# A change to a kernel

A Trainium2 kernel in Tile. Each change is traced through the code before it is run; then its result is given, and at the end why.

## The inputs

From the reference program:

~~~python
kernel_name = 'mk_gnn_resnorm_d2_gnn_r16_2f83c0'
~~~

The reference program's inputs, by name, type and shape:

~~~text
x: float32 [2500, 128]
src: int32 [82500]
dst: int32 [82500]
edge_attr_100: float32 [82500, 100]
edge_weight: float32 [82500]
L0_gnn_mlp_w1: float32 [6, 100, 128]
L0_gnn_mlp_b1: float32 [6, 128]
L0_gnn_mlp_w2: float32 [6, 128, 128]
L0_gnn_mlp_b2: float32 [6, 128]
L0_gnn_conv_w1: float32 [6, 128, 128]
L0_gnn_conv_w2: float32 [6, 128, 128]
L0_gnn_conv_b2: float32 [6, 128]
L0_gnn_lin_w: float32 [6, 128, 128]
L0_gnn_lin_b: float32 [6, 128]
L1_gnn_W1: float32 [3, 128, 128]
L1_gnn_b1: float32 [3, 128]
L1_gnn_W2: float32 [3, 128, 128]
L1_gnn_b2: float32 [3, 128]
L1_gnn_eps: float32 [3]
~~~

## The kernel

This version passes the check below. Parts that the changes do not touch are left out, as marked.

~~~python
import math
from contextlib import ExitStack
import numpy as np
import concourse.bass as bass
import concourse.tile as tile
from concourse import mybir
F32 = mybir.dt.float32
F16 = mybir.dt.float16
F8 = mybir.dt.float8e4
I32 = mybir.dt.int32
AF = mybir.ActivationFunctionType
OP = mybir.AluOpType
AX = mybir.AxisListType
PSUM = bass.MemoryType.PSUM
DRAM = bass.MemoryType.DRAM
N, E, D, G = 2500, 82500, 128, 100
L0, L1 = 6, 3
W = 125
NB = N // W
NE = 645
NTL = 68
NSP = 14
NW = NB + NSP
NG = 5
CAP = 128
R = 104
NS = NB * NW * 128
# ... lines 28 to 30 left out
EAS, W1S, W2S, XS, H1S = 2.0 ** 13, 2.0 ** 8, 64.0, 4.0, 16.0
# ... lines 32 to 42 left out
GROUPS = [g for d in range(0, NB, 2) for g in groups_of_pair(d)]
NP = len(GROUPS)
CHUNKS = [list(range(c, min(NP, c + 3))) for c in range(0, NP, 3)]
NC = len(CHUNKS)
TILES = [x for g in GROUPS for x in g]
# ... lines 48 to 53 stand in the diff
    return 512 * len(t_groups(c)) + 4 * W * len(CHUNKS[c])
def spill_ranges():
    mean = np.full((NB, NB), 72.3)
    var = np.full((NB, NB), 200.0)
    mean[np.arange(NB), np.arange(NB)], var[np.arange(NB), np.arange(NB)] = 197.0, 400.0
    total = NSP * 128
    lo, hi = np.zeros((NB, NB), int), np.zeros((NB, NB), int)
    for d in range(NB):
        for s in range(NB):
            if s < NB // 2:
                a, va, b, vb = mean[d, :s].sum(), var[d, :s].sum(), mean[d, :s + 1].sum(), var[d, :s + 1].sum()
            else:
                a, va = total - mean[d, s:].sum(), var[d, s:].sum()
                b, vb = total - mean[d, s + 1:].sum(), var[d, s + 1:].sum()
            lo[d, s] = max(0, math.floor((a - 3.5 * va ** 0.5) / 128))
            hi[d, s] = min(NSP, math.ceil((b + 3.5 * vb ** 0.5) / 128))
    return lo, hi
LO, HI = spill_ranges()
BLOCKS = {(d, m): [s for s in range(NB) if LO[d, s] <= m < HI[d, s]] for d in range(NB) for m in range(NSP)}
SPW = max(len(b) for b in BLOCKS.values()) * W + 3
def source_end(d, k):
    return W * (BLOCKS[d, k - NB][-1] + 1)
REST = 128
SEQ = [(p, b) for p in range(9) for b in range(5)] + [(REST, b) for b in range(5)]
SEQ += [(p, b) for p in range(9, 128) for b in range(5)]
def edges_of(x):
    p, b = x
# ... lines 81 to 90 stand in the diff
def tables():
    t = np.stack([LO, HI]).reshape(1, 2, NB * NB) * 128.0
    return np.broadcast_to(t, (128, 2, NB * NB)).astype(np.float32).reshape(128, 2 * NB * NB)
def spread():
    e = np.arange(128 * NE)
    return (e + (NW * 128 - E // NB) * np.minimum(e // (E // NB), NB - 1)).astype(np.float32).reshape(128, NE)
def tile_bases():
    t = [W * k if k < NB else W * BLOCKS[d, k - NB][0] for d, k in TILES]
    return np.broadcast_to(np.array(t, np.float32), (128, len(t))).copy()
def adjacency_steps():
    steps = {}
    for d in range(NB):
        for q in range(NG):
            need = [AT[d, 4 * q + 3]]
            need += [AT[d, NB + m] for m in range(NSP) if any(s // 4 == q for s in BLOCKS[d, m])]
            steps.setdefault(max(need) // 4, []).append((d, q))
# ... lines 107 to 112 stand in the diff
        for d, q in dq:
            used[d, q] = p + LAG
    spl = [x for x in TILES if x[1] >= NB]
    sp = tr = 0
    for i, (d, k) in enumerate(spl):
        last = max(used[d, s // 4] for s in BLOCKS[d, k - NB])
        sp = max(sp, sum(1 for x in spl[i:] if AT[x] // 4 <= last))
    bg = [p for p in range(NP) if not is_spill(p)]
    for i, p in enumerate(bg):
# ... lines 122 to 127 stand in the diff
        self.ctx, self.tc, self.nc, self.a, self.out = ctx, tc, tc.nc, a, out
        self.layers = L0
        self.dram = ctx.enter_context(tc.tile_pool(name="dram", bufs=1, space=DRAM))
        self.consts = ctx.enter_context(tc.tile_pool(name="consts", bufs=1))
    def ap(self, t, offset, dims):
        return bass.AP(tensor=t.tensor, offset=t.offset + offset, ap=[list(d) for d in dims])
    def const_tiles(self):
# ... lines 135 to 140 left out
        self.ident = c.tile([128, 128], F16, name="ident")
        nc.vector.tensor_scalar(self.ident, ij, 0.0, None, op0=OP.is_equal)
# ... lines 143 to 149 left out
        self.cols16 = c.tile([128, SPW], F16, name="cols16")
        nc.gpsimd.iota(self.cols16, pattern=[[1, SPW]], base=1, channel_multiplier=0,
                       allow_small_or_imprecise_dtypes=True)
        self.flags = c.tile([128, 32], F32, name="flags")
        nc.vector.memset(self.flags, 0.0)
        self.n_flags = 0
# ... lines 156 to 168 stand in the diff
        eng.dma_start(t[127:128, :E - 127 * NE], self.ap(x, 127 * NE, [[NE, 1], [1, E - 127 * NE]]))
    def load_rows(self, pool, x, dt, name):
        nc = self.nc
# ... lines 172 to 177 left out
    def cosine(self, ang, ln, hpi):
        nc, V = self.nc, self.nc.vector
        V.tensor_scalar(ang, ln, 0.0, CUTOFF, op0=OP.max, op1=OP.min)
        nc.scalar.activation(ang, ang, AF.Sin, bias=hpi, scale=-math.pi / CUTOFF)
        V.tensor_scalar(ang, ang, 1.0, 0.5, op0=OP.add, op1=OP.mult)
        V.scalar_tensor_tensor(ang, ln, CUTOFF, ang, op0=OP.is_le, op1=OP.mult)
        V.scalar_tensor_tensor(ang, ln, 0.0, ang, op0=OP.is_ge, op1=OP.mult)
    def prep(self):
        nc, tc, a, ctx = self.nc, self.tc, self.a, self.ctx
        V = nc.vector
        self.first = ExitStack()
        mp = self.first.enter_context(tc.tile_pool(name="slots", bufs=1, side="right"))
# ... lines 190 to 200 stand in the diff
        ln = pre.tile([128, NE], F32, name="ln")
        V.memset(dst_i[96:, n1:], N - 1)
        V.memset(src_i[96:, n1:], NB * W + W // 2)
# ... lines 204 to 207 left out
        tabs = pre.tile([128, 2, NB * NB], F32, name="tabs")
        nc.sync.dma_start(tabs.rearrange("p a d -> p (a d)"), a["tables"])
        even = pre.tile([128, NE], F32, name="even")
        nc.sync.dma_start(even, a["spread"])
        self.const_tiles()
        nc.gpsimd.memset(self.zero, 0.0)
        self.load_weights(pre)
        for k in range(4):
# ... lines 216 to 222 stand in the diff
            self.scatter_chunk()
    def _slots(self, pre, pp, src_i, dst_i, ln, tabs, even):
        nc, V, P = self.nc, self.nc.vector, self.nc.gpsimd
        nn = NB * NB
        def flat(name, dt=F32):
            return pre.tile([128, NE], dt, name=name)
        def wide(name):
            t = pp.tile([128, 2, 512], F32, name=name)
            return t, t.rearrange("p a b -> p (a b)")[:, :NE]
        parts = ((0, 512), (512, NE))
        ang, cut = flat("ang"), flat("cut")
        hpi = pre.tile([128, 1], F32, name="hpi")
        V.memset(hpi, math.pi / 2)
        P.tensor_scalar(ang, ln, 0.0, CUTOFF, op0=OP.max, op1=OP.min)
        nc.scalar.activation(ang, ang, AF.Sin, bias=hpi, scale=-math.pi / CUTOFF)
# ... lines 238 to 242 left out
        db, sb, rel, key, keep = flat("db"), flat("sb", F16), flat("rel", F16), flat("key", F16), flat("keep", F16)
        V.tensor_scalar(tmp, dst_i, -62.0, 1.0 / W, op0=OP.add, op1=OP.mult)
        V.tensor_scalar(db, tmp, MAGIC, MAGIC, op0=OP.add, op1=OP.subtract)
# ... lines 246 to 248 left out
        V.tensor_scalar(sb, tmp2, MAGIC, MAGIC, op0=OP.add, op1=OP.subtract)
        V.scalar_tensor_tensor(key, rel, 32.0, sb, op0=OP.mult, op1=OP.add)
        ind = pre.tile([128, NB, NE], F16, name="ind")
        tall = pre.tile([128, NB], F32, name="tall")
        tot = pre.tile([128, NB], F32, name="tot")
        for s in range(NB):
# ... lines 255 to 258 left out
            V.tensor_scalar(junk, key, float(s), None, op0=OP.is_equal, op1=OP.add, accum_out=tot[:, s:s + 1])
        eno, dist = flat("eno"), flat("dist")
        P.iota(eno, pattern=[[1, NE]], base=0, channel_multiplier=NE, allow_small_or_imprecise_dtypes=True)
        V.scalar_tensor_tensor(dist, db, -float(E // NB), eno, op0=OP.mult, op1=OP.add)
        V.memset(keep[:, 0:1], 1.0)
        V.tensor_tensor(keep[:, 1:], rel[:, 1:], rel[:, :NE - 1], op=OP.is_equal)
        here = pre.tile([128, 3, NB], F32, name="here")
# ... lines 266 to 272 left out
        def dview(r):
            return here[:, r, :, None].to_broadcast([128, NB, NB])
        def cells(name):
            t = pre.tile([128, NB, NB], F32, name=name)
            return t, t.rearrange("p d s -> p (d s)")
        hp, hflat = cells("hp")
        h2, _ = cells("h2")
        V.tensor_tensor(h2, dview(0), tot[:, None, :].to_broadcast([128, NB, NB]), op=OP.mult)
        V.tensor_tensor(tot, tall, tot, op=OP.subtract)
        V.tensor_tensor(hp, dview(1), tot[:, None, :].to_broadcast([128, NB, NB]), op=OP.mult)
        V.tensor_tensor(hp, hp, h2, op=OP.add)
        cnt = pp.tile([128, 512], F32, name="cnt")
        pfx = pp.tile([128, 512], F32, name="pfx")
        nc.tensor.matmul(pfx[:, :nn], self.upper, hflat, start=True, stop=True)
        nc.tensor.matmul(cnt[:, :nn], self.onesf, hflat, start=True, stop=True)
        pview = pfx[:, :nn].rearrange("p (d s) -> p d s", d=NB)
        init = pre.tile([128, NB], F32, name="init")
# ... lines 290 to 296 stand in the diff
        nc.scalar.activation(junk, rel, AF.Square, bias=-0.5, accum_out=f_span)
        nc.scalar.activation(junk, dist, AF.Relu, bias=-float(E // NB + SLACK - 1), accum_out=f_dist)
        base, away = flat("base"), flat("away")
        nc.scalar.activation(away, db, AF.Copy, scale=float(NW * 128), bias=float(NB * 128 - CAP - 1))
        nc.scalar.activation(base, sb, AF.Copy, scale=128.0, bias=float(CAP - NB * 128))
# ... lines 302 to 307 left out
        gap = pre.tile([128, NB, 1], F32, name="gap")
        half = NB // 2
        lut = pre.tile([128, 2, NB], F32, name="lut")
        diag = pre.tile([128, 2, NB, 128], F16, name="diag")
        _, prank = wide("prank")
        _, pspill = wide("pspill")
        _, pdiff = wide("pdiff")
        full = float(NSP * 128)
        def spills():
            yield lambda: V.tensor_scalar(overf, cnt[:, :nn], float(-CAP), 0.0, op0=OP.add, op1=OP.max)
            yield lambda: V.tensor_tensor_scan(topf, resetf, overf, 0.0, op0=OP.mult, op1=OP.add)
            yield lambda: V.tensor_scalar(gap, top[:, :, NB - 1:], -1.0, full, op0=OP.mult, op1=OP.add)
            yield lambda: V.tensor_reduce(f_over, gap.rearrange("p d o -> p (d o)"), axis=AX.X, op=OP.min)
            yield lambda: V.tensor_tensor(top[:, :, half:], top[:, :, half:], gap.to_broadcast([128, NB, half]), op=OP.add)
            yield lambda: V.tensor_tensor(offf, topf, overf, op=OP.subtract)
            for r in range(2):
                yield lambda r=r: V.tensor_tensor(h2, off, dview(r), op=OP.mult)
                yield lambda r=r: V.tensor_reduce(lut[:, r], h2.rearrange("p d s -> p s d"), axis=AX.X, op=OP.add)
# ... lines 326 to 331 stand in the diff
        def marks():
            for s in range(NB):
                for r in range(2):
                    nc.scalar.activation(diag[:, r, s, :], self.ident, AF.Copy, scale=lut[:, r, s:s + 1])
        for f in spills():
            f()
        bad = pre.tile([128, 2], F32, name="bad")
        pos = flat("pos")
        place = [(r, s) for s in range(NB) for r in range(2)]
        for s in range(NB):
            scan = pre.tile([128, NE], F16, name="scan", bufs=4)
            own = pre.tile([128, NE], F16, name="own", bufs=4)
# ... lines 344 to 349 left out
            if s == 12:
                V.tensor_reduce(f_range, tabs[:, 0], axis=AX.X, op=OP.max)
                V.tensor_scalar(f_span, f_span, -0.25 * NE, None, op0=OP.add)
                V.tensor_scalar(f_order, f_order, -1.0, float(NE - 1), op0=OP.mult, op1=OP.add)
                V.tensor_reduce(bad[:, 0:1], self.flags[:, :self.n_flags], axis=AX.X, op=OP.max)
                pb = pp.tile([128, 512], F32, name="cnt")
                nc.tensor.matmul(pb[:, 0:1], self.onesf, bad[:, 0:1], start=True, stop=True)
            if s == 14:
                V.tensor_scalar(bad[:, 0:1], pb[:, 0:1], 0.0, None, op0=OP.is_gt)
                V.tensor_scalar(bad[:, 1:2], pb[:, 0:1], 0.0, None, op0=OP.is_le)
                nc.scalar.activation(even, even, AF.Copy, scale=bad[:, 0:1])
                nc.scalar.activation(base, base, AF.Copy, scale=bad[:, 1:2])
# ... lines 362 to 374 left out
            for lo, hi in parts:
                nc.tensor.matmul(prank[:, lo:hi], self.ident, own[:, lo:hi], start=(s == 0), stop=(s == NB - 1))
        self.to_columns(pp, ang, self.meta[:, :, 2], nc.scalar.copy)
        V.scalar_tensor_tensor(pos, prank, CAP + 1.0, base, op0=OP.is_lt, op1=OP.mult)
        V.scalar_tensor_tensor(tmp, prank, bad[:, 1:2], away, op0=OP.mult, op1=OP.add)
        V.tensor_tensor(pos, pos, tmp, op=OP.add)
        self.to_columns(pp, pos, self.posq, V.tensor_copy)
    def to_columns(self, pp, t, out, copy):
# ... lines 383 to 389 left out
        copy(out[:, 640:NE], t[:, 640:NE])
    def load_weights(self, p):
        nc, c, a = self.nc, self.consts, self.a
# ... lines 393 to 401 stand in the diff
        self.w2f = p.tile([128, L0, D], F32, name="w2f")
# ... lines 403 to 427 stand in the diff
                    nc.tensor.transpose(t[:, j * W:(j + 1) * W], self.xr[b][:, j, :], self.identf[:W, :W])
                V.tensor_copy(self.hT[:, 4 * b * W:4 * (b + 1) * W], t[:, :4 * W])
            tb = pp.tile([128, 2, L0], F32, name="tb")
            for k in range(2):
                nc.tensor.transpose(tb[:, k], bc[:, k], self.identf[:L0, :L0])
            V.tensor_copy(self.cb, tb)
            aw = p.tile([G + 1, L0, D], F32, name="aw")
# ... lines 435 to 437 left out
            V.tensor_scalar(co, co, float(G), EA_MAX - 1.0, op0=OP.is_lt, op1=OP.mult)
# ... lines 439 to 441 left out
            for b, lo, hi in ((0, 0, 512), (1, 512, L0 * D)):
                nc.tensor.matmul(sw[:, b, :hi - lo], co[:G + 1], awf[:, lo:hi], start=True, stop=True)
                V.tensor_reduce(self.flag(), sw[:, b, :hi - lo], axis=AX.X, op=OP.max)
                fl = self.flags[:, self.n_flags - 1:self.n_flags]
                V.tensor_scalar(fl, fl, PRE_MAX, None, op0=OP.is_ge)
# ... lines 447 to 453 stand in the diff
            V.scalar_tensor_tensor(b2f, b2f, W2S, hi, op0=OP.mult, op1=OP.subtract)
            h1 = p.tile([2, L0, D], F32, name="b2d")
            V.tensor_tensor(h1, hi, b2f, op=OP.subtract)
            V.scalar_tensor_tensor(self.b2[:2], h1, self.identf[:2, 0:1], b2f, op0=OP.mult, op1=OP.add)
    def bank(self, kind, shape=None, dt=F32):
        tags = self.banks[kind]
        n = self.turn.get(tags, 0)
        self.turn[tags] = n + 1
        return self.ps.tile(shape or [128, 512], dt, name=f"ps_{tags[n % len(tags)]}", tag=tags[n % len(tags)])
    def open_main(self):
        nc, tc, c, ctx, V = self.nc, self.tc, self.consts, self.ctx, self.nc.vector
        self.C = c.tile([128, 4 * NP], F32, name="C")
        self.idx = c.tile([128, NB * NSP], I32, name="idx")
        self.xtab = [self.dram.tile([N, D], F32, name=f"xtab{i}") for i in range(2)]
        self.eaD = self.dram.tile([NP, 104, 1024], F16, name="eaD")
        self.STD = self.dram.tile([NC, 128, max(st_len(c) for c in range(NC))], F8, name="STD")
        self.AD = self.dram.tile([NB, 128, NB * W], F16, name="AD")
# ... lines 471 to 474 left out
        self.st = self.edge.enter_context(tc.tile_pool(name="stream", bufs=2))
        self.wk = self.edge.enter_context(tc.tile_pool(name="work", bufs=2))
        self.p0 = self.first.enter_context(tc.tile_pool(name="first", bufs=2, side="right"))
        self.bases = self.p0.tile([128, 4 * NP], F32, name="bases", bufs=1)
# ... lines 479 to 481 left out
        self.banks = {"pre": ("b0",), "w": ("b2", "b3"), "g": ("b4",), "nd": ("b5",), "agg": ("b6",), "tp": ("b1", "b7")}
        self.groups = [(l, p) for l in range(self.layers) for p in range(NP)]
        self.info = {}
        self.xs = {}
        self.xready = set()
        self.later = {}
    def make_x(self, l, b):
        nc, V = self.nc, self.nc.vector
# ... lines 490 to 500 stand in the diff
        V.tensor_tensor(xl, x32f, xh, op=OP.subtract)
        self.xs[l, b] = (xh, xl)
        for lo, hi in ((0, 112), (112, W)):
            nc.sync.dma_start(self.ap(self.xtab[l % 2], (4 * b * W + lo) * D, [[D, hi - lo], [W * D, 4], [1, D]]), x32[lo:hi])
        self.xready.add((l, b))
    def load_edges(self, k):
        nc, er = self.nc, self.er[k % 4]
        if 5 * k >= len(SEQ):
            return
        p, _ = SEQ[5 * k]
        ea = self.a["ea"]
        if p == REST:
            nc.sync.dma_start(er[:127, :, :G], self.ap(ea, 640 * G, [[NE * G, 127], [G, 5], [1, G]]))
        elif p < 127:
            nc.sync.dma_start(er[:, :, :G], self.ap(ea, p * NE * G, [[G, 128], [128 * G, 5], [1, G]]))
        else:
            n = edges_of((p, 4))
            nc.sync.dma_start(er[:, :4, :G], self.ap(ea, p * NE * G, [[G, 128], [128 * G, 4], [1, G]]))
            nc.sync.dma_start(er[:n, 4, :G], self.ap(ea, (p * NE + 512) * G, [[G, n], [1, G]]))
    def scatter_chunk(self):
        nc, tc = self.nc, self.tc
        k, b = divmod(self.scattered, 5)
        x = SEQ[self.scattered]
        o = 5 * x[0]
        self.scattered += 1
        er, n = self.er[k % 4], edges_of(x)
# ... lines 527 to 536 stand in the diff
    def prep_load(self, c):
        nc = self.nc
        while self.scattered < bound(GROUPS[CHUNKS[c][-1]][-1][0]):
            self.scatter_chunk()
        rw = self.p0.tile([128, 12, R], F32, name="rw", bufs=2)
        for j, p in enumerate(CHUNKS[c]):
            g = GROUPS[p]
            for i, n in ((0, 4),) if g[0][0] == g[3][0] else ((0, 2), (2, 2)):
                s0 = g[i][0] * NW + g[i][1]
                ld = nc.sync.dma_start(rw[:, 4 * j + i:4 * j + i + n, :],
                                       self.ap(self.rows, s0 * 128 * R, [[R, 128], [128 * R, n], [1, R]]))
                self.tc.add_to_no_dep_group("rows", ld.ins)
        self.rw[c] = rw
    def prep_cols(self, c):
        nc, V = self.nc, self.nc.vector
        rw = self.rw[c]
        n = 4 * len(CHUNKS[c])
        o = 4 * CHUNKS[c][0]
        lo = self.p0.tile([128, 3, 12], F32, name="loc", bufs=3)
        V.scalar_tensor_tensor(lo[:, 0, :n], rw[:, :n, G + 1], EAS, self.bases[:, o:o + n], op0=OP.mult, op1=OP.subtract)
        nc.scalar.activation(self.C[:, o:o + n], rw[:, :n, G + 3], AF.Copy)
        a = 0
        while a < n:
# ... lines 560 to 563 left out
            V.tensor_scalar(lo[:, 1, a:b], rw[:, a:b, G + 2], EAS, float(-W * d), op0=OP.mult, op1=OP.add)
            a = b
        for j, p in enumerate(CHUNKS[c]):
# ... lines 567 to 570 left out
        self.loc[c] = lo
        self.ew[c] = self.st.tile([104, 3, 2, 512], F16, name="ew", bufs=3)
        self.ST[c] = self.st.tile([128, self.stw], F8, name="ST", bufs=6)
    def views(self, l, p):
        c = p // 3
        ST = self.ST[l * NC + c]
        tg = t_groups(c)
        s0 = 512 * len(tg) + 4 * W * (p % 3)
        S = ST[:, s0:s0 + 4 * W].rearrange("p (k n) -> p k n", k=4)
# ... lines 580 to 591 left out
        self.pt[p] = t
    def prep_halves(self, p):
        nc, V = self.nc, self.nc.vector
        c, j = divmod(p, 3)
        ew, t = self.ew[c], self.pt.pop(p)
        nc.scalar.activation(ew[:, j, 0, :], t[:104], AF.Copy, scale=EAS)
        V.scalar_tensor_tensor(ew[:, j, 1, :], t[:104], EAS, ew[:, j, 0, :], op0=OP.mult, op1=OP.subtract)
        n = len(CHUNKS[c])
        if j == n - 1:
            nc.sync.dma_start(self.ap(self.eaD, 3 * c * 104 * 1024, [[1024, 104], [104 * 1024, n], [1, 1024]]),
                              ew[:, :n].rearrange("p a b c -> p a (b c)"))
    def prep_marks(self, p):
        V = self.nc.vector
        c, j = divmod(p, 3)
        lo = self.loc[c]
        _, S = self.views(0, p)
        for i in range(4):
            V.tensor_scalar(S[:, i, :], self.cols16[:, :W], lo[:, 1, 4 * j + i:4 * j + i + 1], None,
                            op0=OP.is_equal, saturate=False)
        if not is_spill(p):
            self.tr[p] = self.p0.tile([128, 4, 128], F16, name="tr", bufs=RING_TR)
        for i, (d, k) in enumerate(GROUPS[p]):
            if k < NB:
                r, n = self.tr[p][:, i, :], 128
            else:
                self.sp[d, k] = self.p0.tile([128, SPW], F16, name="sp", bufs=RING_SP)
                n = W * len(BLOCKS[d, k - NB]) + 3
                r = self.sp[d, k][:, :n]
            V.tensor_scalar(r, self.cols16[:, :n], lo[:, 0, 4 * j + i:4 * j + i + 1], None, op0=OP.is_equal)
    def prep_turn(self, p):
        nc = self.nc
        c = p // 3
        if not is_spill(p):
            T, _ = self.views(0, p)
            t = self.bank("tp", [128, 4, 128], F16)
# ... lines 627 to 634 stand in the diff
    def adjacency(self, d, q):
        nc = self.nc
        p = self.bank("tp")
        for b in range(4):
            s = 4 * q + b
            o = AT[d, s]
            mm = [(self.tr[o // 4][:, b, :], o)]
            for m in range(LO[d, s], HI[d, s]):
                x = (s - BLOCKS[d, m][0]) * W
                mm.append((self.sp[d, NB + m][:, x:x + 128], AT[d, NB + m]))
            for i, (t, o) in enumerate(mm):
                nc.tensor.matmul(p[:, b * W:(b + 1) * W], t, self.views(0, o // 4)[1][:, o % 4, :],
                                 start=(i == 0), stop=(i == len(mm) - 1))
        st = self.p0.tile([128, 4 * W], F16, name="ast", bufs=2)
        nc.scalar.activation(st, p[:, :4 * W], AF.Copy)
        nc.sync.dma_start(self.ap(self.AD, d * 128 * NB * W + q * 4 * W, [[NB * W, 128], [1, 4 * W]]), st)
    def load_chunk(self, l, c):
        nc = self.nc
        n = len(CHUNKS[c])
        ew = self.st.tile([104, 3, 2, 512], F16, name="ew", bufs=3)
        nc.sync.dma_start(ew[:, :n].rearrange("p a b c -> p a (b c)"),
                          self.ap(self.eaD, 3 * c * 104 * 1024, [[1024, 104], [104 * 1024, n], [1, 1024]]))
        ST = self.st.tile([128, self.stw], F8, name="ST", bufs=6)
        nc.sync.dma_start(ST[:, :st_len(c)], self.STD[c][:, :st_len(c)])
        self.ew[l * NC + c], self.ST[l * NC + c] = ew, ST
    def end_of(self, p):
# ... lines 661 to 667 stand in the diff
        for i in range(4):
            m = self.spill_at[p] + i
            nc.gpsimd.indirect_dma_start(
                out=G4[:, i, :], out_offset=None, in_=self.xtab[l % 2][:self.end_of(p), :],
                in_offset=bass.IndirectOffsetOnAxis(ap=self.idx[:, m:m + 1], axis=0))
        self.info[t]["G"] = G4
    def sA(self, t):
        nc = self.nc
        l, g = self.groups[t]
        ew = self.ew[l * NC + g // 3]
        p = self.bank("pre")
        for i, (a, b) in enumerate(((0, 0), (0, 1), (1, 0))):
            nc.tensor.matmul(p, self.w1[:, a, l, :], ew[:G + 1, g % 3, b, :], start=(i == 0), stop=(i == 2))
        self.info[t]["pre"] = p
    def sB(self, t):
# ... lines 683 to 685 left out
        nc.scalar.activation(e, f["pre"], AF.Exp, scale=1.0 / (EAS * W1S))
        f["e"] = e
    def sB2(self, t):
# ... lines 689 to 691 left out
        f["hh"] = self.wk.tile([128, 512], F16, name="hh", bufs=6)
        nc.scalar.activation(f["h"], f["e"], AF.Ln, bias=0.5, scale=0.5)
        nc.scalar.activation(f["hh"], f["e"], AF.Ln, bias=0.5, scale=0.5)
    def sC(self, t):
        f = self.info[t]
        f["hl"] = self.wk.tile([128, 512], F16, name="hl", bufs=4)
# ... lines 698 to 701 left out
    def sD(self, t):
# ... lines 703 to 705 left out
        w = self.bank("w")
        nc.tensor.matmul(w, self.ones16, self.b2[:, l, None, :].to_broadcast([128, 4, D]), start=True, stop=False)
# ... lines 708 to 714 left out
        if not is_spill(g):
            q = GROUPS[g][0][1] // 4
            p = self.bank("g")
            xh, xl = self.xs[l, q]
            T, _ = self.views(l, g)
            for j in range(4):
# ... lines 721 to 726 stand in the diff
        _, g = self.groups[t]
        f = self.info[t]
        gc = self.wk.tile([128, 4, D], F32, name="gc")
        V.tensor_tensor(gc, f["G"], self.C[:, 4 * g:4 * g + 4, None].to_broadcast([128, 4, D]), op=OP.mult)
        f["gc"] = gc
    def sE2(self, t):
        V = self.nc.vector
# ... lines 734 to 736 left out
    def sM(self, t):
        f = self.info[t]
        f["mh"] = self.wk.tile([128, 512], F16, name="mh", bufs=4)
        self.nc.scalar.activation(f["mh"], f["msg"], AF.Copy)
    def sL(self, t):
        f = self.info[t]
        f["ml"] = self.wk.tile([128, 512], F16, name="ml", bufs=3)
        self.nc.vector.tensor_tensor(f["ml"], f["msg"], f["mh"], op=OP.subtract)
    def sF(self, t):
# ... lines 746 to 748 left out
        _, S = self.views(l, g)
        for j, (d, k) in enumerate(GROUPS[g]):
            first, last = self.ends[d]
            if d % 4 == 0 and 4 * g + j == first:
                self.agg = self.bank("agg")
            o = self.agg[:, d % 4 * W:(d % 4 + 1) * W]
# ... lines 755 to 758 left out
        if d % 4 == 3 and 4 * g + 3 == self.ends[d][1]:
            self.node_stage(t, l, d // 4, self.agg)
    def node_stage(self, t, l, b, agg):
        nc, V, wk = self.nc, self.nc.vector, self.wk
        n = 4 * W
        f = {}
# ... lines 765 to 773 stand in the diff
            r = wk.tile([128, n], F32, name="nr", bufs=1)
            nc.scalar.activation(e, x2, AF.Abs, bias=cb)
            V.tensor_scalar(r, x2, cb, 0.0, op0=OP.add, op1=OP.max)
            nc.scalar.activation(e, e, AF.Exp, scale=-1.0)
            nc.scalar.activation(e, e, AF.Ln, bias=self.half, scale=0.5)
            V.tensor_tensor(r, r, e, op=OP.add)
# ... lines 780 to 786 stand in the diff
            if l + 1 < self.layers:
                self.make_x(l + 1, b)
            else:
                self.norm_first(b)
        for i, s in zip((0, 1, 2, 3, 3), (n1, n2, n3, n4, n5)):
            self.later.setdefault(t + 4 + i, []).append(s)
    def prep_step(self, u, fs):
        if 0 <= u < NP:
            for f in fs:
# ... lines 796 to 808 stand in the diff
            if 0 <= pl < NP and pl % 3 == 0:
                self.prep_load(pl // 3)
            if pl < NP:
                want = bound(max(x[0] for x in GROUPS[min(NP - 1, max(0, pl + 10))]))
                for _ in range(4):
# ... lines 814 to 819 stand in the diff
            while gq < n and gq <= t + GA:
                l, p = self.groups[gq]
                if is_spill(p):
                    if not all((l, b) in self.xready for b in range((self.end_of(p) - 1) // (4 * W) + 1)):
                        break
                    if l == 0 and gq >= t + PR:
# ... lines 826 to 828 left out
            if t == NP:
                self.first.close()
                self.late = self.ctx.enter_context(self.tc.tile_pool(name="late", bufs=1, side="right"))
                self.open_late()
            if t == n - 20:
                self.load_pairs(0, 0, self.late)
# ... lines 835 to 840 stand in the diff
                while at.get(f, 0) <= min(t + off, n - 1):
                    f(at.get(f, 0))
                    at[f] = at.get(f, 0) + 1
            self.prep_step(t + PR - LAG, (self.prep_pairs,))
# ... lines 845 to 851 stand in the diff
        self.v2 = p.tile([128, L1, D], F32, name="v2", bufs=1)
        self.vb1 = p.tile([128, L1], F32, name="vb1", bufs=1)
        self.vb2 = p.tile([128, L1, D], F32, name="vb2", bufs=1)
        self.eye = p.tile([128, L1, 2, D], F16, name="eye", bufs=1)
# ... lines 856 to 863 left out
        tb = self.bank("nd")
# ... lines 865 to 868 left out
        V.tensor_scalar(ep, ep, 1.0, None, op0=OP.add)
# ... lines 870 to 873 left out
    def norm(self, y, out, pool):
        nc, V = self.nc, self.nc.vector
        m = pool.tile([W, 4, 4], F32, name="lnm", bufs=2)
        q = pool.tile([W, 4, D], F32, name="lnq", bufs=1)
        V.tensor_reduce(m[:, 0], y, axis=AX.X, op=OP.add)
        V.tensor_scalar(m[:, 0], m[:, 0], 1.0 / D, None, op0=OP.mult)
        V.tensor_tensor(y, y, m[:, 0, :, None].to_broadcast([W, 4, D]), op=OP.subtract)
        V.tensor_tensor(q, y, y, op=OP.mult)
# ... lines 882 to 892 left out
        V = self.nc.vector
        n = v.shape[0]
        f = self.flag()[:n]
        V.tensor_scalar(tmp, v, lim, None, op0=OP.is_lt)
        V.tensor_reduce(f, tmp, axis=AX.X, op=OP.min)
# ... lines 898 to 903 left out
        nc, V, p = self.nc, self.nc.vector, self.late
# ... lines 905 to 917 left out
        nc, V = self.nc, self.nc.vector
        hh = p.tile([W, 4, D], F16, name=f"lh{b}")
        hl = p.tile([W, 4, D], F16, name=f"ll{b}")
        nc.scalar.activation(hh, h, AF.Copy, scale=H1S)
# ... lines 922 to 931 left out
        nc, V = self.nc, self.nc.vector
# ... lines 933 to 994 left out
    def verdict(self):
        nc, V = self.nc, self.nc.vector
        with self.tc.tile_pool(name="vd", bufs=1) as p, self.tc.tile_pool(name="vdp", bufs=1, space=PSUM) as pp:
# ... lines 998 to 1006 left out
    def general(self):
        nc, tc, a, V = self.nc, self.tc, self.a, self.nc.vector
        with ExitStack() as ctx:
# ... lines 1010 to 1022 left out
            hT = c.tile([128, N], F32, name="gh")
            agg = c.tile([128, N], F32, name="gagg")
# ... lines 1025 to 1033 left out
            def bank(name):
                return ps.tile([128, 512], F32, name=name)
# ... lines 1036 to 1140 left out
            for l in range(L1):
# ... lines 1142 to 1149 left out
                V.scalar_tensor_tensor(agg, hT, cols[:, 2:3], agg, op0=OP.mult, op1=OP.add)
                for b in range(NG):
                    t = bank("gt")
                    nc.tensor.matmul(t[:, :n], w[0], agg[:, b * n:(b + 1) * n], start=True, stop=True)
                    h = p.tile([128, n], F32, name="gn")
                    nc.scalar.activation(h, t[:, :n], AF.Relu, bias=cols[:, 0:1])
                    t = bank("gu")
# ... lines 1157 to 1159 left out
                    V.tensor_tensor(r, t[:W].rearrange("p (j f) -> p j f", j=4), bb[:W, None, :].to_broadcast([W, 4, D]),
# ... lines 1161 to 1168 left out
def run_net(tc, a, out, force=False, layers=L0):
    engines = {getattr(mybir.EngineType, e) for e in ("PE", "Activation", "DVE", "SP")}
    with ExitStack() as top:
        net = Net(top, tc, a, out)
        net.layers = layers
        with ExitStack() as ctx, tc.manual_schedule(engines=engines):
            net.ctx = ctx
            net.prep()
            net.weights()
            net.early.close()
# ... lines 1179 to 1184 stand in the diff
            tc.nc.vector.memset(net.flag(), 1.0)
        v = net.verdict()
        with tc.If(v > 0):
            net.general()
INPUTS = {"x": "x", "src": "src", "dst": "dst", "ea": "edge_attr_100", "edge_weight": "edge_weight",
          "w1": "L0_gnn_mlp_w1", "b1": "L0_gnn_mlp_b1", "w2": "L0_gnn_mlp_w2", "b2": "L0_gnn_mlp_b2",
          "c1": "L0_gnn_conv_w1", "c2": "L0_gnn_conv_w2", "cb2": "L0_gnn_conv_b2", "lw": "L0_gnn_lin_w",
# ... lines 1192 to 1207 left out
~~~

## The check

Each version is built for the chip and then run in the instruction-level simulator with its race detector on. The run must end, and the outputs must be finite and agree with the reference within bounds. A version can fail by a data race, a semaphore race, a deadlock, NaN or inf, wrong values, a read of memory that it has not written, or a refusal by the build. The simulator fills memory that was never written with NaN and refuses most reads of bytes that still belong to an earlier tile. Tile gives a tile its slot at its first write; tiles of one tag take their slots in the order in which the code first writes them, while other ready work may be reordered; a deadlock over slots is found when the kernel is built.

## Change 1, to the kernel above

~~~diff
--- before.py
+++ after.py
@@ -48,6 +48,8 @@
 AT = {x: o for o, x in enumerate(TILES)}
 def is_spill(p):
     return GROUPS[p][0][1] >= NB
+SPILLS = [p for p in range(NP) if is_spill(p)]
+TURNED = {p for i, p in enumerate(SPILLS) if i % 2 == 0}
 def t_groups(c):
     return [p for p in CHUNKS[c] if not is_spill(p)]
 def st_len(c):
@@ -81,10 +83,6 @@
     if p == REST:
         return 127
     return min(128, E - p * NE - 128 * b)
-def window_end(x):
-    p, b = x
-    e = E - 1 if p == REST else p * NE + 128 * b + edges_of(x) - 1
-    return (min(NB - 1, (e + NS - E) // (NW * 128)) + 1) * NW * 128
 def bound(d):
     x = (d + 1) * (E // NB) + SLACK
     return max([50] + [i + 1 for i, (p, b) in enumerate(SEQ) if p < REST and p * NE + 128 * b < x])
@@ -107,6 +105,7 @@
     return steps
 ADJ = adjacency_steps()
 LAG = 2
+PR = 5
 def ring_sizes():
     used = {}
     for p, dq in ADJ.items():
@@ -122,6 +121,7 @@
         d, k = GROUPS[p][0]
         tr = max(tr, sum(1 for x in bg[i:] if x <= used[d, k // 4]))
     return sp, tr
+SPT = 4 * max(sum(q in TURNED for q in range(p, p + PR)) for p in range(NP))
 RING_SP, RING_TR = ring_sizes()
 class Net:
     def __init__(self, ctx, tc, a, out):
@@ -156,13 +156,10 @@
     def flag(self):
         self.n_flags += 1
         return self.flags[:, self.n_flags - 1:self.n_flags]
-    def clear_rows(self, k):
-        nc = self.nc
-        for _ in range(k):
-            d = self.cleared
-            self.cleared += 1
-            nc.sync.dma_start(self.ap(self.rows, d * NW * 128 * R, [[NW * R, 128], [NW * R // 4, 4], [1, NW * R // 4]]),
-                              self.zero[:, None, :].to_broadcast([128, 4, NW * R // 4]))
+    def clear_rows(self):
+        n = NSP * R
+        for d in range(NB):
+            self.nc.sync.dma_start(self.ap(self.rows, (d * NW + NB) * 128 * R, [[n, 128], [1, n]]), self.zero)
     def load_flat(self, eng, t, x):
         eng.dma_start(t[:112], self.ap(x, 0, [[NE, 112], [1, NE]]))
         eng.dma_start(t[112:127], self.ap(x, 112 * NE, [[NE, 15], [1, NE]]))
@@ -190,11 +187,11 @@
         self.posq = mp.tile([128, NE], I32, name="posq")
         self.meta = mp.tile([128, NE, 3], F32, name="meta")
         self.er = [mp.tile([128, 5, R], F32, name=f"er{i}") for i in range(4)]
-        self.zero = mp.tile([128, NW * R // 4], F32, name="zero")
         self.rows = self.dram.tile([NS, R], F32, name="rows")
-        self.cleared, self.scattered = 0, 0
+        self.scattered = 0
         self.early = ExitStack()
         pre = self.early.enter_context(tc.tile_pool(name="pre", bufs=1))
+        self.zero = pre.tile([128, NSP * R], F32, name="zero")
         n1 = E - 127 * NE
         src_i = pre.tile([128, NE], I32, name="src_i")
         dst_i = pre.tile([128, NE], I32, name="dst_i")
@@ -216,7 +213,7 @@
             V.memset(self.er[k][:, :, G:G + 1], 1.0)
         for k in range(3):
             self.load_edges(k)
-        self.clear_rows(10)
+        self.clear_rows()
         with tc.tile_pool(name="prep", bufs=1, space=PSUM) as pp:
             self._slots(pre, pp, src_i, dst_i, ln, tabs, even)
         for _ in range(20):
@@ -290,7 +287,7 @@
         V.tensor_tensor(h2, pview, dview(0), op=OP.mult)
         V.tensor_reduce(init, h2.rearrange("p d s -> p s d"), axis=AX.X, op=OP.add)
         V.tensor_scalar(init, init, 2047.0, None, op0=OP.min)
-        f_span, f_dist, f_over, f_range, f_cross = (self.flag() for _ in range(5))
+        f_span, f_dist, f_over, f_range, f_cross, f_few = (self.flag() for _ in range(6))
         f_order = self.flag()
         junk = pre.tile([128, NE], F16, name="junka", bufs=2)
         nc.scalar.activation(junk, keep, AF.Copy, accum_out=f_order[:, 0:1])
@@ -326,6 +323,8 @@
             yield lambda: V.tensor_scalar(lut, lut, 2047.0, 0.0, op0=OP.min, op1=OP.max)
             yield lambda: V.tensor_tensor(lut[:, 1], lut[:, 1], lut[:, 0], op=OP.subtract)
             yield marks
+            yield lambda: V.tensor_reduce(f_few, cnt[:, :nn], axis=AX.X, op=OP.min)
+            yield lambda: V.tensor_scalar(f_few, f_few, -1.0, float(CAP), op0=OP.mult, op1=OP.add)
             yield lambda: V.tensor_scalar(f_over, f_over, -1.0, None, op0=OP.mult)
             yield lambda: V.tensor_tensor(h2, pview, dview(2), op=OP.mult)
             yield lambda: V.tensor_reduce(f_cross, h2.rearrange("p d s -> p (d s)"), axis=AX.X, op=OP.max)
@@ -393,9 +392,7 @@
         self.w1 = c.tile([G + 1, 2, L0, D], F16, name="w1")
         self.w2 = c.tile([128, 2, L0, D], F16, name="w2")
         self.b2 = c.tile([128, L0, D], F16, name="b2")
-        self.c1 = c.tile([128, L0, D], F32, name="c1")
-        self.c2 = c.tile([128, L0, D], F32, name="c2")
-        self.lw = c.tile([128, L0, D], F32, name="lw")
+        self.cl = [c.tile([128, 3, D], F32, name=f"cl{i}") for i in range(2)]
         self.cb = c.tile([128, 2, L0], F32, name="cb")
         self.hT = c.tile([128, N], F32, name="hT")
         self.w1f = p.tile([G + 1, L0, D], F32, name="w1f")
@@ -403,25 +400,25 @@
         self.b2f = p.tile([2, L0, D], F32, name="b2f")
         self.bc = p.tile([L0, 2, D], F32, name="bc")
         self.xr = [p.tile([W, 4, D], F32, name=f"xr{b}") for b in range(NG)]
-        nc.sync.dma_start(self.c1, a["c1"].rearrange("l g f -> g l f"))
+        self.load_nodes(0)
         for b in range(NG):
             for lo, hi in ((0, 112), (112, W)):
                 nc.sync.dma_start(self.xr[b][lo:hi], self.ap(a["x"], (4 * b * W + lo) * D, [[D, hi - lo], [W * D, 4], [1, D]]))
         nc.sync.dma_start(self.w1f[:G], a["w1"].rearrange("l g f -> g l f"))
         nc.sync.dma_start(self.w1f[G:], self.ap(a["b1"], 0, [[L0 * D, 1], [D, L0], [1, D]]))
         nc.sync.dma_start(self.w2f, a["w2"].rearrange("l g f -> g l f"))
-        for t, n in ((self.c2, "c2"), (self.lw, "lw")):
-            nc.sync.dma_start(t, a[n].rearrange("l g f -> g l f"))
         nc.sync.dma_start(self.b2f, self.ap(a["b2"], 0, [[0, 2], [D, L0], [1, D]]))
         nc.sync.dma_start(self.bc[:, 0], a["cb2"])
         nc.sync.dma_start(self.bc[:, 1], a["lb"])
+    def load_nodes(self, l):
+        for k, n in enumerate(("c1", "c2", "lw")):
+            self.nc.sync.dma_start(self.cl[l % 2][:, k], self.a[n][l])
     def weights(self):
         nc, c, V = self.nc, self.consts, self.nc.vector
         w1f, w2f, b2f, bc = self.w1f, self.w2f, self.b2f, self.bc
         self.ones16 = c.tile([128, 128], F16, name="ones16")
         V.memset(self.ones16, 1.0)
         with self.tc.tile_pool(name="wl", bufs=1) as p, self.tc.tile_pool(name="wp", bufs=1, space=PSUM) as pp:
-            V.tensor_scalar(self.c1, self.c1, XS, None, op0=OP.mult)
             for b in range(NG):
                 t = pp.tile([128, 512], F32, name="px", bufs=2)
                 for j in range(4):
@@ -447,7 +444,6 @@
             for w, f, s in ((self.w1, w1f, W1S), (self.w2, w2f, W2S)):
                 V.tensor_scalar(w[:, 0], f, s, None, op0=OP.mult)
                 V.scalar_tensor_tensor(w[:, 1], f, s, w[:, 0], op0=OP.mult, op1=OP.subtract)
-            V.tensor_scalar(self.c2, self.c2, 1.0 / (W2S * XS), None, op0=OP.mult)
             V.memset(self.b2, 0.0)
             hi = p.tile([2, L0, D], F16, name="b2h")
             V.tensor_scalar(hi, b2f, W2S, None, op0=OP.mult)
@@ -490,11 +486,11 @@
         p = self.bank("nd")
         for j in range(4):
             s = 4 * b + j
-            nc.tensor.matmul(p[:W, j * D:(j + 1) * D], self.hT[:, s * W:(s + 1) * W], self.c1[:, l, :],
+            nc.tensor.matmul(p[:W, j * D:(j + 1) * D], self.hT[:, s * W:(s + 1) * W], self.cl[l % 2][:, 0],
                              start=True, stop=True)
         x32 = self.wk.tile([W, 4, D], F32, name="x32", bufs=1)
         x32f = x32.rearrange("p j f -> p (j f)")
-        nc.scalar.activation(x32f, p[:W], AF.Copy)
+        nc.scalar.activation(x32f, p[:W], AF.Copy, scale=XS)
         xh = self.wk.tile([W, 4 * D], F16, name=f"xh{b}")
         xl = self.wk.tile([W, 4 * D], F16, name=f"xl{b}")
         V.tensor_copy(xh, x32f)
@@ -527,10 +523,8 @@
         if b == 0:
             nc.scalar.activation(er[:, :, G + 1:], self.meta[:, o:o + 5, :], AF.Copy)
             self.load_edges(k + 3)
-            if self.cleared < NB:
-                self.clear_rows(1)
         i = nc.gpsimd.indirect_dma_start(
-            out=self.rows[:window_end(x), :], out_offset=bass.IndirectOffsetOnAxis(ap=self.posq[:n, o + b:o + b + 1], axis=0),
+            out=self.rows, out_offset=bass.IndirectOffsetOnAxis(ap=self.posq[:n, o + b:o + b + 1], axis=0),
             in_=er[:n, b, :], in_offset=None)
         tc.declare_no_dep(i.ins, group="rows", reason="slots are unique, and a window is read once its edges are in")
         tc.add_to_no_dep_group("rows", i.ins)
@@ -627,8 +621,23 @@
             for i in range(4):
                 nc.tensor.transpose(t[:, i, :], self.tr[p][:, i, :], self.ident)
             nc.scalar.activation(T, t, AF.Copy, saturate=False)
+        elif p in TURNED:
+            self.turn_spills(p, (0, 1))
         if p == CHUNKS[c][-1]:
             nc.sync.dma_start(self.STD[c][:, :st_len(c)], self.ST[c][:, :st_len(c)])
+    def turn_spills(self, p, js):
+        nc = self.nc
+        for j in js:
+            d, k = GROUPS[p][j]
+            n = len(BLOCKS[d, k - NB])
+            t = self.bank("tp", [128, 8, 128], F16)
+            for b in range(n):
+                nc.tensor.transpose(t[:, b, :], self.sp[d, k][:, b * W:b * W + 128], self.ident)
+            self.spT[d, k] = self.p0.tile([128, 7, 128], F8, name="spT", bufs=SPT)
+            nc.scalar.activation(self.spT[d, k][:, :n], t[:, :n], AF.Copy, saturate=False)
+    def prep_rest(self, p):
+        if p in TURNED:
+            self.turn_spills(p, (2, 3))
     def prep_pairs(self, p):
         for d, q in ADJ.get(p, ()):
             self.adjacency(d, q)
@@ -661,7 +670,7 @@
         return max(source_end(d, k) for d, k in GROUPS[p])
     def sG(self, t):
         l, p = self.groups[t]
-        if not is_spill(p):
+        if not is_spill(p) or (l == 0 and p in TURNED):
             return
         nc = self.nc
         G4 = self.wk.tile([128, 4, D], F32, name="G", bufs=4)
@@ -721,6 +730,16 @@
                 o = p[:, j * D:(j + 1) * D]
                 nc.tensor.matmul(o, T[:W, j, :], xh[:, j * D:(j + 1) * D], start=True, stop=False)
                 nc.tensor.matmul(o, T[:W, j, :], xl[:, j * D:(j + 1) * D], start=False, stop=True)
+            f["G"] = p.rearrange("p (j f) -> p j f", j=4)
+        elif l == 0 and g in TURNED:
+            p = self.bank("g")
+            for j, (d, k) in enumerate(GROUPS[g]):
+                o = p[:, j * D:(j + 1) * D]
+                T = self.spT.pop((d, k))
+                mm = [(b, s, x) for b, s in enumerate(BLOCKS[d, k - NB]) for x in range(2)]
+                for i, (b, s, x) in enumerate(mm):
+                    nc.tensor.matmul(o, T[:W, b, :], self.xs[0, s // 4][x][:, s % 4 * D:(s % 4 + 1) * D],
+                                     start=(i == 0), stop=(i == len(mm) - 1))
             f["G"] = p.rearrange("p (j f) -> p j f", j=4)
     def sE(self, t):
         V = self.nc.vector
@@ -765,9 +784,9 @@
         h = self.hT[:, b * n:(b + 1) * n]
         def n1():
             f["ag"] = wk.tile([128, n], F32, name="ag", bufs=1)
-            V.tensor_copy(f["ag"], agg[:, :n])
+            V.tensor_scalar(f["ag"], agg[:, :n], 1.0 / (W2S * XS), None, op0=OP.mult)
             f["x2"] = self.bank("nd")
-            nc.tensor.matmul(f["x2"][:, :n], self.c2[:, l, :], f["ag"], start=True, stop=True)
+            nc.tensor.matmul(f["x2"][:, :n], self.cl[l % 2][:, 1], f["ag"], start=True, stop=True)
         def n2():
             x2, cb = f["x2"][:, :n], self.cb[:, 0, l:l + 1]
             e = wk.tile([128, n], F32, name="na", bufs=1)
@@ -780,7 +799,7 @@
             f["s"] = r
         def n3():
             f["lin"] = self.bank("nd")
-            nc.tensor.matmul(f["lin"][:, :n], self.lw[:, l, :], f["s"], start=True, stop=True)
+            nc.tensor.matmul(f["lin"][:, :n], self.cl[l % 2][:, 2], f["s"], start=True, stop=True)
         def n4():
             V.scalar_tensor_tensor(h, f["lin"][:, :n], self.cb[:, 1, l:l + 1], h, op0=OP.add, op1=OP.add)
         def n5():
@@ -796,13 +815,13 @@
                 f(u)
     def edge_layers(self):
         n = len(self.groups)
-        self.ST, self.ew, self.rw, self.loc, self.tr, self.sp, self.pt = {}, {}, {}, {}, {}, {}, {}
+        self.ST, self.ew, self.rw, self.loc, self.tr, self.sp, self.pt, self.spT = {}, {}, {}, {}, {}, {}, {}, {}
         self.stw = max(st_len(c) for c in range(NC))
         self.spill_at = {p: 4 * i for i, p in enumerate(p for p in range(NP) if is_spill(p))}
         self.ends = {d: (min(AT[d, k] for k in range(NW)), max(AT[d, k] for k in range(NW))) for d in range(NB)}
         gq = 0
         at = {}
-        LD, GA, PR = 5, 5, 7
+        LD, GA = 5, 5
         self.info = {t: {} for t in range(n)}
         for t in range(-LD - PR - 3, n + 12):
             pl = t + PR + LD
@@ -814,6 +833,9 @@
                     if self.scattered < want:
                         self.scatter_chunk()
             self.prep_step(t + PR - 1, (self.prep_halves, self.prep_turn))
+            l, p = divmod(t, NP)
+            if t >= 0 and p == 16 and l + 1 < self.layers:
+                self.load_nodes(l + 1)
             u = t + 7
             if NP <= u < n and self.groups[u][1] % 3 == 0:
                 self.load_chunk(self.groups[u][0], self.groups[u][1] // 3)
@@ -835,6 +857,7 @@
             if t == NP:
                 self.banks.update(g=("b4", "b7"), pre=("b0", "b1"))
             late = t >= NP
+            self.prep_step(t + PR - 1, (self.prep_rest,))
             for off, f in ((5 if late else 3, self.sA), (4 if late else 3, self.sB), (-2, self.sM),
                            (4 if late else 3, self.sB2), (-1, self.sE), (-3, self.sL), (-1, self.sE2), (0, self.sD),
                            (-4, self.sF), (2 if late else 1, self.sC)):
@@ -845,7 +868,7 @@
             self.prep_step(t + PR, (self.prep_rows, self.prep_marks))
             for s in self.later.pop(t, []):
                 s()
-        assert not self.later and self.scattered == len(SEQ) and self.cleared == NB
+        assert not self.later and self.scattered == len(SEQ)
     def open_late(self):
         nc, a, p, V = self.nc, self.a, self.late, self.nc.vector
         self.v1 = p.tile([128, L1, D], F32, name="v1", bufs=1)
@@ -1179,6 +1202,8 @@
             net.open_main()
             for b in range(NG):
                 net.make_x(0, b)
+                for _ in range(5):
+                    net.scatter_chunk()
             net.edge_layers()
             net.dense_layers()
         if force:
~~~

### Trace

1. Hunks in order.
- `SPILLS`, `TURNED`: every second spill group.
- `window_end` removed.
- `PR = 5` becomes a global (was a local 7); `SPT` is the ring size of the new tag `spT`.
- `clear_rows` zeroes only the 14 spill windows of each block in DRAM `rows`; `zero` moves to pool `pre`, shape [128, 1456].
- New flag `f_few` from PSUM `cnt`.
- `c1`, `c2`, `lw` become two tiles `cl0`, `cl1`, filled by `load_nodes`; the scales `XS` and `1/(W2S*XS)` move to `make_x` and `n1`.
- The scatter writes `out=self.rows` whole, with no clearing inside.
- `turn_spills`, `prep_rest`: PSUM `tp` tiles [128, 8, 128] F16, SBUF `spT` F8.
- `sG` skips turned groups in layer 0; `sD` forms their `G` in bank `g` from `spT` and `xs`.
- `edge_layers`: `load_nodes(l + 1)` at `p == 16`, a `prep_rest` step.
- `run_net`: 25 more `scatter_chunk` calls.

2. Clearing addresses. Block d starts at `(d * NW + NB) * 128 * R` and covers 128 × 1456 = 14·128·104 elements, which is windows 20 to 33. For d = 19 the end is 20·34·128·104 = NS·R, the last element of `rows`. The source `self.zero` is [128, 1456] and is written by `nc.gpsimd.memset(self.zero, 0.0)` before the call. Shapes agree and the range is in bounds.

3. Who writes windows 0 to 19 of each block? `prep_load` reads 128 full rows per tile: `[[R, 128], [128 * R, n], [1, R]]`. Before, the clear covered all 34 windows. Now only the scatter writes the main windows, so slot (d, s, r) is written only if cell (d, s) has more than r edges.

4. Cell counts. E / 400 cells = 82500 / 400 = 206.25 on average. `spill_ranges` expects an overflow of 72.3 off the diagonal and 197 on it; adding CAP = 128 gives 200.3 and 325. Check: 19 × 200.3 + 325 = 4130, against E // NB = 4125, so the constants agree. With variance 200 the deviation is 14.1, and 128 lies 5.1 deviations under 200. The input generator is not printed, but the constants of the kernel put every cell above 128. On the fast path `prank < CAP + 1` sends ranks 1 to 128 to the main window, which then fills completely.

5. `f_few`. It is `128 - min(cnt)`, at most 0 when every cell holds 128. `cnt` is written by `matmul(cnt[:, :nn], self.onesf, hflat, ...)` before `spills()` runs, and the one PSUM input on VectorE is legal. `bad` takes the maximum over flags and sums it over partitions; `f_few` near −30 cannot raise that maximum, since other flags sit in the same reduce. One more column of the 32 in `flags` is used; the full count of `flag()` calls is in lines left out. With `bad` raised, the spread layout takes the place of the ranked slots, but that path needs a flag that the passing inputs do not raise.

6. Order of clear against scatter. The clears are not in the group "rows": only scatters and `prep_load` loads call `add_to_no_dep_group`. All 20 clears are now traced in `prep` before the first `scatter_chunk`, and each scatter names all of `rows`, so every scatter and every load carries a dependency on the clears. The removed per-chunk `clear_rows(1)` takes with it only the staggered waits it created. `zero` is released with `early`, after its DMA readers, by the pool release.

7. Order of scatter against load. `declare_no_dep(i.ins, group="rows")` frees a scatter from earlier group members; a load is only added, so it depends on the scatters traced before it. `while self.scattered < bound(...)` still precedes each load. Could the widened `out` add a cycle? It adds dependencies only on earlier traced instructions. Earlier scatters number 20 + 25 = 45, below the floor of 50 in `bound`, and `SEQ` has 645 entries, so the final assert still depends on `bound(19)`, unchanged. The `er` ring keeps `load_edges(k + 3)` into slot (k+3) % 4, last read by chunk k−1.

8. `cl` double buffer. `load_nodes(l + 1)` at t = l·NP + 16 overwrites `cl[(l+1) % 2]`, last read by layer l−1. NP is 20·34/4 = 170. The last `sF` of layer l−1 runs at t = l·NP + 3 (offset −4), and `n1` to `n5` at up to t + 7 = l·NP + 10; `n3` reads at +9. All precede 16 in trace order. First reader of the new data: `make_x(l + 1, 0)` after d = 3 ends at group 33, t about 44, later than 16. For l = 0, `cl1` is first written at t = 16; for l = 5 the guard stops the load; for t ≥ n, l = 6 fails the guard.

9. Scales. `XS = 4` and `1/256` are powers of two, so moving them across the matmul changes no rounding. `general` loads its own weights in lines left out; no printed line still names `c1`, `c2`, `lw` tiles.

10. `turn_spills` shapes. The PSUM tile is 8·128·2 = 2048 bytes, one bank. `spT` holds 7 blocks, so n ≤ 7 is needed. For d = 0 the means run 197, 72.3, …: middle window m = 7 (896 to 1024) takes s < 10 with HI > 7, b + 3.5σ > 896: s = 9: 848 + 164 yes; s = 8: 775 + 157 = 932 yes; s = 7: 703 + 148 = 851 no. For s ≥ 10, a = 1792 − 72.3(20 − s): s = 10: 1069 − 157 = 912, LO 7; s = 11: 1141 − 148 = 993, LO 7; s = 12: 1214 − 140, LO 8. That gives 4. For m = 5 (640 to 768): b + 3.5σ > 640 from s = 5 (558 + 131); a − 3.5σ < 768 up to s = 9 (775 − 157): 5. For d = 12, m = 5: s = 6 (506 + 131 = 637) fails, s = 7 to 9 pass, s = 10: 944 − 164 = 780 fails: 3. These stay under 7. The last slice ends at (n−1)·125 + 128 = 125n + 3, exactly the width written in `prep_marks`. Each transpose output is a unit-step run of 128, the aligned form that the Trainium skill, PSUM — Partial Sum Buffer, gives as landing at its own addresses.

11. Overlapping columns. Block b's slice includes 3 columns of block b+1, which land on partitions 125 to 127; `T[:W, b, :]` drops them. Empty spill rows are zero from the clear; their `C` is 0, so `gc` is 0 whatever one-hot row they give.

12. Timing of `spT`. `prep_marks(p)` runs at t = p − 5; both turns at t = p − 4; `sD(p)` pops at t = p. Allocation for p follows `sD` of p − 5, so live groups are p − 4 to p, five groups, the window `range(p, p + PR)` times 4 tiles. The ring matches exactly. `sp` is read at p − 4, earlier than its adjacency use, so `RING_SP` suffices.

13. `xs` lifetimes. Tags `xh{b}` have 2 slots: layers 0 and 1, so `xs[0, ·]` survives all of layer 0. The F8 stationary with F16 moving operand has the same form as the `T`, `xh` matmul above it. Each j is one closed group on its own columns; a later `start=True` clears bits only, data of earlier j stays.

14. PR from 7 to 5. `ew`, `loc` are made in `prep_cols`, whose call is left out; halves at t + 4 still precede `sA` at t + 3. The gather guard `gq >= t + PR` tightens with PR. Shorter lead holds fewer `ST` slots. Space: `spT` adds 896 bytes × SPT (8), 7 KiB; consts drop 9216 − 3072 = 6 KiB and `slots` drops 3.5 KiB; the total cannot be formed.

15. Weighing. No certain fault was found. Possible ones, in order: an SBUF or slot refusal at build, then an unwritten main row. The riskiest new access is the `prep_load` read of uncleared main windows, closed by cell counts near 200 against `CAP = 128` and the `bound` loop. The forecast is a pass.

Verdict before the run: it passes the check (chance of passing: 66 in 100).

### Result

The version passed the check.

## Why change 1 passed

A near version read memory that it had not written, or went out of bounds:

~~~text
RuntimeError: Attempt to read data for sbuf tensor cl1_116 (id: 30) accessed memory that's uninitialized
~~~

From that version to this one:

~~~diff
--- before.py
+++ after.py
@@ -835,5 +835,5 @@
             self.prep_step(t + PR - 1, (self.prep_halves, self.prep_turn))
             l, p = divmod(t, NP)
-            if t >= 0 and p == NP // 2 and l + 1 < self.layers:
+            if t >= 0 and p == 16 and l + 1 < self.layers:
                 self.load_nodes(l + 1)
             u = t + 7
~~~

The tightest place is the new double buffer `cl0`, `cl1`. The load for layer l + 1 must be traced after the last reader of layer l − 1 and before the first reader of layer l + 1. The line `if t >= 0 and p == 16 and l + 1 < self.layers:` puts it there.

With NP = 20·34/4 = 170, the last `sF` of a layer runs 3 steps into the next one. `n3` then reads `self.cl[l % 2][:, 2]` at −1 + 4 + 2 = 5, before 16, since `sF` passes its group index, not the loop step, to `node_stage`. The first reader of the new weights is `make_x(l + 1, 0)` in `n5`. It follows block 3, which ends at group 33: `sF` at 37, `n5` at 33 + 4 + 3 = 40, after 16.

The near version loaded at `p == NP // 2`, which is 85. `make_x(1, 0)` was then traced at t = 40, before any write to `cl1`, since `load_weights` fills only `cl0`. The message names `cl1_116` as uninitialized; it does not name the reader, which is likely the matmul on `self.cl[l % 2][:, 0]`.

The rule comes from the code: a write must be traced before its first read, because dependencies follow trace order. A chip was not run.

The trace in hindsight. Step 8 decided it: it placed the load at 16 between the last old reader and the first new reader. Its conclusion holds, but its step numbers are false: the `t` in `self.later.setdefault(t + 4 + i, [])` is the group index given to `sF`, so the offset of 4 was counted twice. `n3` reads at +5, not +9, `n5` runs at +6, not +10, and the first new reader is at 40, not 44.

Steps 4 and 5 rested on an unprinted input generator and an uncounted number of `flag()` calls. Step 9 rested on left-out lines of `general`, step 14 on a left-out call and an unformed space total, step 10 on three sampled windows. The result settles the space and slot doubts, the limits of 32 flags and 7 blocks, and, for these inputs, the uncleared main windows. Step 15 ranked that window read as the riskiest access; the near run failed at a read of `cl1` before its load instead.

To carry over. When per-layer weights move into two alternating tiles inside a software-pipelined loop, compute the step of the last reader of the old layer and of the first reader of the new one, including calls deferred through `self.later`, and check that the load is traced between them.
